# A change to a kernel

A Trainium2 kernel in raw Bass. Each change is traced through the code before it is run; then its result is given, and at the end why.

## The inputs

From the reference program:

~~~python
kernel_name = 'mk_xattn_seq_d4_seqx_r4_b0dc74'
~~~

The reference program's inputs, by name, type and shape:

~~~text
x: float32 [4, 512, 512]
ctx_2048: float32 [4, 1024, 512]
mask_BxS2_bf1: bool [4, 1024]
L0_xattn_ln1_w: float32 [512]
L0_xattn_ln1_b: float32 [512]
L0_xattn_ln2_w: float32 [512]
L0_xattn_ln2_b: float32 [512]
L0_xattn_maa_x: float32 [512]
L0_xattn_maa_w1: float32 [512, 160]
L0_xattn_maa_w2: float32 [5, 32, 512]
L0_xattn_maa_stack: float32 [5, 512]
L0_xattn_time_decay: float32 [512]
L0_xattn_decay_w1: float32 [512, 64]
L0_xattn_decay_w2: float32 [64, 512]
L0_xattn_faaaa: float32 [32, 16]
L0_xattn_Wr: float32 [512, 512]
L0_xattn_Wk: float32 [512, 512]
L0_xattn_Wv: float32 [512, 512]
L0_xattn_Wg: float32 [512, 512]
L0_xattn_Wo: float32 [512, 512]
L0_xattn_gn_w: float32 [512]
L0_xattn_gn_b: float32 [512]
L0_xattn_ffn_maa_k: float32 [512]
L0_xattn_ffn_maa_r: float32 [512]
L0_xattn_ffn_Wk: float32 [512, 512]
L0_xattn_ffn_Wr: float32 [512, 512]
L0_xattn_ffn_Wv: float32 [512, 512]
L1_xattn_ln1_w: float32 [512]
L1_xattn_ln1_b: float32 [512]
L1_xattn_ln2_w: float32 [512]
L1_xattn_ln2_b: float32 [512]
L1_xattn_maa_x: float32 [512]
L1_xattn_maa_w1: float32 [512, 160]
L1_xattn_maa_w2: float32 [5, 32, 512]
L1_xattn_maa_stack: float32 [1, 5, 512]
L1_xattn_time_decay: float32 [512]
L1_xattn_td_w1: float32 [512, 64]
L1_xattn_td_w2: float32 [64, 512]
L1_xattn_u: float32 [32, 16, 1]
L1_xattn_Wr: float32 [512, 512]
L1_xattn_Wk: float32 [512, 512]
L1_xattn_Wv: float32 [512, 512]
L1_xattn_Wg: float32 [512, 512]
L1_xattn_Wo: float32 [512, 512]
L1_xattn_gn_w: float32 [512]
L1_xattn_gn_b: float32 [512]
L1_xattn_ffn_maa_k: float32 [512]
L1_xattn_ffn_maa_r: float32 [512]
L1_xattn_Wfk: float32 [512, 512]
L1_xattn_Wfr: float32 [512, 512]
L1_xattn_Wfv: float32 [512, 512]
L2_xattn_ln1_w: float32 [512]
L2_xattn_ln1_b: float32 [512]
L2_xattn_ln2_w: float32 [512]
L2_xattn_ln2_b: float32 [512]
L2_xattn_maa_x: float32 [512]
L2_xattn_maa_w1: float32 [512, 160]
L2_xattn_maa_w2: float32 [5, 32, 512]
L2_xattn_maa_stack: float32 [1, 5, 512]
L2_xattn_time_decay: float32 [512]
L2_xattn_td_w1: float32 [512, 64]
L2_xattn_td_w2: float32 [64, 512]
L2_xattn_u: float32 [32, 16, 1]
L2_xattn_Wr: float32 [512, 512]
L2_xattn_Wk: float32 [512, 512]
L2_xattn_Wv: float32 [512, 512]
L2_xattn_Wg: float32 [512, 512]
L2_xattn_Wo: float32 [512, 512]
L2_xattn_gn_w: float32 [512]
L2_xattn_gn_b: float32 [512]
L2_xattn_ffn_maa_k: float32 [512]
L2_xattn_ffn_maa_r: float32 [512]
L2_xattn_Wfk: float32 [512, 512]
L2_xattn_Wfr: float32 [512, 512]
L2_xattn_Wfv: float32 [512, 512]
L3_xattn_Wq: float32 [512, 512]
L3_xattn_Wk: float32 [512, 512]
L3_xattn_Wv: float32 [512, 512]
L3_xattn_Wo: float32 [512, 512]
L3_xattn_ln_gamma: float32 [512]
L3_xattn_ln_beta: float32 [512]
L3_xattn_gate: float32 [1]
~~~

## The kernel

This version passes the check below. Parts that the changes do not touch are left out, as marked.

~~~python
from contextlib import ExitStack
import numpy as np
import concourse.bass as bass
from concourse import mybir
F32 = mybir.dt.float32
F32R = mybir.dt.float32r
U8 = mybir.dt.uint8
ALU = mybir.AluOpType
ACT = mybir.ActivationFunctionType
AX_X = mybir.AxisListType.X
P = 128
LAYERS = 3
B, T, E, H = 4, 512, 512, 32
S = E // H
KT = E // P
CHUNKS = 2
TC = T // CHUNKS
COLS = B * TC
HALF = COLS // 2
HB = B // 2
DM, DD = 32, 64
STREAMS = 5
EPS = 1e-5
JH = 8
STEPS = S + 1
AH = 16
AD = E // AH
SK = 1024
ST = SK // P
TT = T // P
HPT = P // AD
SCALE = AD ** -0.5
SQ = SK // 4
# ... lines 34 to 36 left out
SLOT = KT * E
WK, WV, WR, WG, WO, WFR, WFK, WFV = range(8)
NW = 8
NSLOT = 2
SLOT_LOADS = NW // NSLOT
ORDER = ["k", "v", "r", "w", "g"]
FAN = {"k": 0, "w": 1, "v": 2, "r": 3, "g": 4}
M_MIX, M_ACC, M_MEAN1, M_RSTD1, M_WFV, M_CHUNK = 0, 40, (48, 49, 50, 51), (55, 57), 68, 76
M_WO, M_MEAN2, M_RSTD2 = (52, 53, 54, 56, 58, 61, 62, 64), (59, 60, 65, 66), (63, 67)
J_W1, J_PROJ, J_GSUM, J_GVAR, J_VAR1, J_WFK, J_CHUNK = 0, 4, 48, 49, (50, 51), 62, 70
J_VAR2, J_WFR = (52, 54), (53, 55, 56, 57, 58, 59, 60, 61)
MIX_AHEAD = 12
G_STEPS = (0, 0, 0, 4, 8, 12, 16, 20)
G_OUT = (0, 1, 2, 4, 8, 12, 15, 19)
RING = 4
GQ = 4
J_AT = {"k": J_PROJ, "v": J_PROJ + 8, "r": J_PROJ + 16, "td": J_PROJ + 24, "w": J_PROJ + 28, "g": J_PROJ + 36}
CONSTS = 5
X_STORED = 16 * (1 + 2 * LAYERS * CHUNKS)
UNITS = KT * TT
Q_PART, K_PART = (0, 0, 1, 1), (0, 1, 0, 1)
A_VAR, A_T, A_PER = 0, 1, 1 + HPT * UNITS
A_HEAD = HPT * UNITS
def projected(step):
    j, part = step // TT, step % TT
    tiles = [("k", j + 1, part)] if part < 2 and j + 1 < KT else []
    return tiles + ([("q", j + 2)] if part == 1 and j + 2 < KT else [])
D_ORDER = [("mean", 0), ("mean", 1), ("q", 0), ("q", 1), ("rstd", 0), ("rstd", 1), ("k", 0, 0), ("k", 0, 1)] + [("v", st) for st in range(ST)]
for _step in range(UNITS + 2):
    D_ORDER += [("out", _step - 2)] if _step >= 2 else []
    D_ORDER += [("t", _step - 1, h) for h in range(HPT)] if 1 <= _step <= UNITS else []
    D_ORDER += projected(_step)
D_ORDER += [("wo", m) for m in range(KT)]
D_AT = {tile: n for n, tile in enumerate(D_ORDER)}
D_PER = len(D_ORDER)
class Count:
    def __init__(self, sem, per, credit=0):
        self.sem, self.per, self.credit, self.n = sem, per, credit, 0
    def inc(self, instruction, by=1):
        self.n += by
        instruction.then_inc(self.sem, by)
    def at(self, turn, n):
        return turn * self.per + (n + self.credit)
    def close(self):
        assert self.n == self.per, (self.sem, self.n, self.per)
def build(nc, a):
    ctx = ExitStack()
    with ctx:
        mem = ctx.enter_context(nc.sbuf_tensor("mem", [P, 4096 * 6], F32))
        psum = ctx.enter_context(nc.psum_tensor("psum", [P, 8, 512], F32))
        def sb(name, shape, dt=F32):
            return ctx.enter_context(nc.sbuf_tensor(name, shape, dt))
        def sem(name):
            return ctx.enter_context(nc.semaphore(name))
        def view(at, pattern=None, size=None, **dims):
            v = mem[:, at:at + size] if at < 4096 * 6 else mem2[:, at - 4096 * 6:at - 4096 * 6 + size]
            return v.rearrange(pattern, **dims) if pattern else v
# ... lines 94 to 109 left out
        with nc.sbuf_tensor("mem2", [P, 22840], F32) as mem2:
            pass
        side = ctx.enter_context(nc.sbuf_tensor("side", [P, 3 * 4096], F32))
        rest = ctx.enter_context(nc.sbuf_tensor("rest", [P, 22840 - 3 * 4096], F32))
        x = view(0, "p (k b t) -> p k b t", 4096, k=KT, b=B)
        hm = {s: view(4096 + 4096 * n, "p (i t) -> p i t", 4096, i=S) for n, s in enumerate("krwvg")}
        rr = view(4096 * 2, "p (m c) -> p m c", 4096, m=KT)
        x_new = view(4096 * 2, "p (k b t) -> p k b t", 4096, k=KT, b=B)
        kk = view(4096 * 1, "p (m c) -> p m c", 4096, m=KT)
        th_a = view(4096 * 5, None, COLS)
        th_b = view(4096 * 5 + COLS, None, COLS)
        tdh = view(4096 * 5 + 2 * COLS, None, COLS)
        xl = view(4096 * 3, "p (k b t) -> p k b t", 4096, k=KT, b=B)
        xl_sq = view(4096 * 1, "p (k b t) -> p k b t", 4096, k=KT, b=B)
        A = 4096 * 6
# ... lines 125 to 127 left out
        ROW = JH * (TC + 1)
        kv_flat = [view(A + ROW * n, None, ROW) for n in range(4)]
        s_flat = view(A + 8224, None, ROW)
        wt_flat = [view(A + at, None, ROW) for at in (10280, 16688)]
        kv = [t.rearrange("p (j t) -> p j t", j=JH) for t in kv_flat]
        s_ext = s_flat.rearrange("p (j t) -> p j t", j=JH)
        wt = [t.rearrange("p (j t) -> p j t", j=JH) for t in wt_flat]
        kr2 = view(A + 16688, "p (i t) -> p i t", JH * TC, i=JH)
        ruk = view(A + 16432, None, TC)
        ruk2 = view(4096 * 5 + 3 * COLS, "p (n t) -> p n t", 2 * TC, n=2)
        std = [ruk, view(A + 16688, None, TC)]
        att = hm["v"]
        gd = view(A, "p (j t) -> p j t", 4096, j=S)
        gsq = view(A + 4096, "p (j t) -> p j t", 4096, j=S)
        ogc = view(A + 4096, "p (k b t) -> p k b t", 4096, k=KT, b=B)
        gsum = view(A + 12336, None, TC)
        gstd = view(A + 12336 + TC, None, TC)
        R = A + 18744
        ring = [view(R + SLOT * n, None, SLOT) for n in range(NSLOT)]
        def par(at, n=0):
            return pars[:, at + n:at + n + 1]
        def par1(at, n=0):
            return pars1[:, at + n:at + n + 1]
        def bank_m(n):
            return psum[:, n % RING, :]
        def bank_j(n):
            return psum[:, RING + n % RING, :]
# ... lines 155 to 166 left out
        m_free = Count(sem("m_free"), M_CHUNK, RING)
        j_full = Count(sem("j_full"), J_CHUNK, J_CHUNK)
        j_free = Count(sem("j_free"), J_CHUNK, RING)
        layer_set = sem("layer_set")
# ... lines 171 to 177 left out
        lmix_ready = Count(sem("lmix_ready"), 2)
        mix_ready = Count(sem("mix_ready"), 2 * STREAMS)
        w_ready = Count(sem("w_ready"), 8)
        ruk_step = Count(sem("ruk_step"), 7)
# ... lines 182 to 193 left out
        first_m_full = Count(sem("first_m_full"), 6)
        first_m_free = Count(sem("first_m_free"), 6, RING)
        first_j_full = Count(sem("first_j_full"), 2)
        first_j_free = Count(sem("first_j_free"), 2, RING)
        first_sq = Count(sem("first_sq"), 2)
        first_rstd = Count(sem("first_rstd"), 2)
        first_xn = Count(sem("first_xn"), 2 * (KT - 1))
        first_xa = Count(sem("first_xa"), 2 * KT)
        first_sx = Count(sem("first_sx"), 2 * KT)
        j_end = {s: J_AT["td"] + 4 if s == "w" else J_AT[s] + 8 for s in ORDER}
        used_by = [(j_full, J_AT["k"] + 8), (j_full, J_AT["v"] + 8), (j_full, J_AT["r"] + 8), (j_full, J_AT["g"] + 8),
                   (m_full, M_WO[-1] + 1), (j_full, J_WFR[-1] + 1), (j_full, J_WFK + 8), (m_full, M_WFV + 8)]
        class Norm:
            def __init__(self, turn, m, j, halves, channels, tiles, halves0, channels0, src, diff, squares):
                self.turn, self.src, self.diff, self.squares = turn, src, diff, squares
                self.m_full, self.m_free = m
                self.j_full, self.j_free = j
                self.sq, self.rstd = halves
                self.xn, self.xa, self.sx = channels
                self.mean, self.spread, self.var = tiles
                self.halves0, self.channels0 = halves0, channels0
            def half_at(self, n):
                return self.halves0 + n + 1
            def channel_at(self, n, k):
                return self.channels0 + KT * n + k + 1
            def xn_at(self, n, k):
                return self.halves0 * (KT - 1) + (KT - 1) * n + k + 1
        def norm1(it):
            return Norm(it, (m_full, m_free), (j_full, j_free), (sq_ready, rstd_ready), (xn_ready, xa_ready, sx_ready), (M_MEAN1, M_RSTD1, J_VAR1),
                        0, 2 * KT, xl, xl, xl_sq)
        def norm2(it):
            return Norm(it, (m_full, m_free), (j_full, j_free), (sq_ready, rstd_ready), (xn_ready, xa_ready, sx_ready), (M_MEAN2, M_RSTD2, J_VAR2),
                        2, 0, x, mix[0], mix[1])
        def norm_first():
            return Norm(0, (first_m_full, first_m_free), (first_j_full, first_j_free), (first_sq, first_rstd), (first_xn, first_xa, first_sx),
                        ((0, 1, 2, 3), (4, 5), (0, 1)), 0, 0, xl, xl, xl_sq)
# ... lines 230 to 275 left out
        def bank_a(n):
            return psum[:, 4 + n % 2, :]
        def bank_d(n):
            return psum[:, 6 + n % 2, :]
        def banks_s(n):
            return psum[:, 2 * (n % 2):2 * (n % 2) + 2, :]
        part_order = [tile for tile in D_ORDER if tile[0] in "kq"]
        def part(tile, n):
            if tile[0] == "k":
                return k_part[n][:, tile[2] * 512:tile[2] * 512 + 512]
            return q_part[tile[1] % 2][n]
        def sides(b, e):
            return b * (16 * 2 * HPT * HPT * (KT // 2)) + 16 * 2 * HPT * HPT * (e // 2 + 1)
        def half(t, n):
            return t[:, :, HB * n:HB * n + HB, :]
        def half2(t, n):
            return half(t, n).rearrange("p k b t -> p k (b t)")
        def over(t, n):
            return t.rearrange("p (o c) -> p o c", o=1).broadcast_to((P, n, t.shape[1]))
        def kv_free(engine, it, step):
            if step >= 4:
                jh, n = (step - 4) // STEPS, (step - 4) % STEPS
                if n == S:
                    engine.wait_ge(m_full.sem, m_full.at(it, M_ACC + RING * jh + RING))
                else:
                    engine.wait_ge(acc_done.sem, acc_done.at(it, jh * S + n + 1))
        block = ctx.enter_context(nc.Block())
        @block.sync
        def _(sp):
# ... lines 305 to 307 left out
            def x_half(to, chunk, n):
                return to[chunk].rearrange("p (k b t) -> p k b t", k=KT, b=B)[:, :, HB * n:HB * n + HB, :]
# ... lines 310 to 316 left out
            def load_context(b):
                sp.dma_start(an.rearrange("p k s -> p (k s)"), a["ctx"][bass.ds(b, 1), :, :].rearrange("o p n -> (o p) n")).then_inc(cx_loaded, 16)
            def load_mask(b):
                sp.dma_start(mask_u, a["mask"][bass.ds(b, 1), :].broadcast_to((P, SK))).then_inc(mask_loaded, 16)
            def layer_traffic(layer, last):
                after = None if last else sp.snap(layer + 1)
                for chunk in range(CHUNKS):
                    it = layer * CHUNKS + chunk if last else sp.snap(layer * CHUNKS + chunk)
                    def load_weight(n):
                        tiles, end = used_by[n - NSLOT] if n >= NSLOT else used_by[n - NSLOT + NW]
                        sp.wait_ge(tiles.sem, tiles.at(it, end if n >= NSLOT else end - tiles.per))
                        src = a["big"][layer, n] if last else a["big"][bass.ds(layer, 1), n, :, :].rearrange("o p n -> (o p) n")
                        sp.dma_start(ring[n % NSLOT], src).then_inc(slot_loaded[n % NSLOT], 16)
                    if chunk == CHUNKS - 1:
                        sp.wait_ge(lmix_ready.sem, lmix_ready.at(it, 2))
                        if last:
                            sp.sem_inc(pars1_loaded, 16)
                        else:
                            sp.dma_start(pars1[:], a["pars1"][bass.ds(after, 1), :, :].rearrange("o p n -> (o p) n")).then_inc(pars1_loaded, 16)
                    for n in range(WO + 1):
                        load_weight(n)
                        if n == WG and chunk == CHUNKS - 1 and not last:
                            sp.wait_ge(j_full.sem, j_full.at(it, J_AT["w"] + 8))
                            sp.dma_start(small[:], a["small"][bass.ds(after, 1), :, :].rearrange("o p n -> (o p) n")).then_inc(small_loaded, 16)
                    load_weight(WFR)
                    sp.wait_ge(scan_set.sem, scan_set.at(it, 2 * S))
                    for n in range(2):
                        sp.dma_start(half(xl, n), x_half(a["xs"], 1 - chunk, n)).then_inc(xl_loaded[n], 16)
                    for n in range(GQ):
                        sp.wait_ge(og_ready.sem, og_ready.at(it, n + 1))
                        j = slice(S // GQ * n, S // GQ * (n + 1))
                        sp.dma_start(a["og"][:, j, :], att[:, j, :]).then_inc(og_stored, 16)
                    sp.wait_ge(og_stored, it * (16 * GQ) + 16 * GQ)
                    for b in range(B):
                        sp.dma_start(ogc[:, :, b, :], a["og"].rearrange("(b k h) j t -> b (h j) k t", b=B, k=KT)[b]).then_inc(og_loaded[b // HB], 16)
                    load_weight(WFK)
                    load_weight(WFV)
                    if chunk == CHUNKS - 1 and not last:
                        sp.wait_ge(fmix_ready.sem, fmix_ready.at(it, 4))
                        sp.dma_start(pars[:], a["pars"][bass.ds(after, 1), :, :].rearrange("o p n -> (o p) n")).then_inc(pars_loaded, 16)
                    if chunk == CHUNKS - 1 and last:
                        sp.wait_ge(xa_ready.sem, xa_ready.at(it, xa_ready.per))
                        sp.wait_ge(og_loaded[1], (it + 1) * (16 * HB))
                        for n in range(4):
                            sp.dma_start(at_w[n].rearrange("p k e -> p (k e)"), a["at_w"][n]).then_inc(at_loaded, 16)
                        sp.dma_start(lnp[:], a["at_ln"]).then_inc(at_loaded, 16)
# ... lines 363 to 373 left out
            def load_x(to, b, loaded):
                for c in range(CHUNKS):
                    sp.dma_start(to[:, :, c * TC:(c + 1) * TC],
                                 a["xs"][c].rearrange("p (k b t) -> p k b t", k=KT, b=B)[:, :, bass.ds(b, 1), :].rearrange("p k o t -> p k (o t)")).then_inc(loaded, 16)
# ... lines 378 to 380 left out
            def side_by_side(b, e):
                sp.wait_ge(d_free.sem, d_free.at(b, D_AT["k", e, 1] + 1))
                for g in range(HPT):
                    for h in range(HPT):
                        to, of = slice(AD * g, AD * g + AD), slice(AD * h, AD * h + AD)
                        sp.dma_start(k_side[e % 2][to, h, :], k_part[K_PART[g]][of, :]).then_inc(side_loaded[e % 2], 16)
                        sp.dma_start(q_side[e % 2][to, h, :], q_part[e % 2][Q_PART[g]][of, :]).then_inc(side_loaded[e % 2], 16)
# ... lines 388 to 407 left out
        def _(pe):
# ... lines 409 to 412 left out
            def norm_tile(norm, n):
                pe.wait_ge(norm.m_free.sem, norm.m_free.at(norm.turn, n + 1 - RING))
                return bank_m(n)
            def means(norm, n):
                for b in range(HB * n, HB * n + HB):
                    t = norm_tile(norm, norm.mean[b])
                    for k in range(KT):
                        last = mm(t[:, 0:TC], ones[:], norm.src[:, k, b, :], start=k == 0, stop=k == KT - 1)
                    norm.m_full.inc(last)
            def variances(norm, n):
                pe.wait_ge(norm.sq.sem, norm.sq.at(norm.turn, norm.half_at(n)))
                pe.wait_ge(norm.j_free.sem, norm.j_free.at(norm.turn, norm.var[n] + 1 - RING))
                t = bank_j(norm.var[n])
                for k in range(KT):
                    for q in range(P // H):
                        last = mm(t[H * q:H * q + H, 0:TC], ones[:, 0:H], norm.squares[:, k, HB * n + q % HB, :], start=k == 0, stop=k == KT - 1, skip_group_check=True)
                norm.j_full.inc(last)
            def spread(norm, n):
                pe.wait_ge(norm.rstd.sem, norm.rstd.at(norm.turn, norm.half_at(n)))
                t = norm_tile(norm, norm.spread[n])
                for o in range(HB):
                    last = mm(t[:, o * TC:(o + 1) * TC], pick[:, o, :], std[n], start=True, stop=True, skip_group_check=True)
                norm.m_full.inc(last)
# ... lines 436 to 443 left out
            with pe.Fori(0, LAYERS) as layer:
                with pe.Fori(0, CHUNKS) as chunk:
                    it = pe.snap(layer * CHUNKS + chunk)
                    def tile_m(n):
                        pe.wait_ge(m_free.sem, m_free.at(it, n + 1 - RING))
                        return bank_m(n)
                    def tile_j(n):
                        pe.wait_ge(j_free.sem, j_free.at(it, n + 1 - RING))
                        return bank_j(n)
                    def weight(n):
                        pe.wait_ge(slot_loaded[n % NSLOT], it * (16 * SLOT_LOADS) + 16 * (n // NSLOT + 1))
                        return ring[n % NSLOT]
                    pe.wait_ge(small_loaded, layer * 16 + 16)
                    def first_factor(n, part):
                        pe.wait_ge(lmix_ready.sem, lmix_ready.at(it, n + 1))
                        t = tile_j(J_W1 + 2 * n + part)
                        for k in range(KT):
                            last = mm(t, w1[:, k, DM * part:DM * part + P], half2(mix[1], n)[:, k, :], start=k == 0, stop=k == KT - 1)
                        j_full.inc(last)
                    def second_factor(q, n, k):
                        f = FAN[ORDER[q]]
                        if q == 0 and k == 0:
                            pe.wait_ge(j_free.sem, j_free.at(it, J_W1 + 2 * n + 2))
                        t = tile_m(M_MIX + 8 * q + 4 * n + k)
                        cols = slice(n * HALF, (n + 1) * HALF)
                        m_full.inc(mm(t, w2[:, f, P * k:P * k + P], (th_a if f < 4 else th_b)[:, cols], start=True, stop=True))
                    def second_factors(first, end):
                        for n in range(first, end):
                            second_factor(n // 8, n % 8 // KT, n % KT)
                    first_factor(0, 0)
                    first_factor(0, 1)
                    first_factor(1, 0)
                    second_factors(0, KT)
                    first_factor(1, 1)
                    second_factors(KT, MIX_AHEAD)
                    def project(q, s, pair):
                        t = tile_j(J_AT[s] + pair)
                        for o in range(2):
                            i, cols = 2 * pair + o, slice(o * TC, (o + 1) * TC)
                            if s == "w":
                                for b in range(B):
                                    last = mm(t[H * b:H * b + H, cols], td2[:, i, :], tdh[:, b * TC:(b + 1) * TC], start=True, stop=True)
                            else:
                                for k in range(KT):
                                    for b in range(B):
                                        last = mm(t[H * b:H * b + H, cols], w[:, k, i, :], mix[q % 2][:, k, b, :], start=k == 0, stop=k == KT - 1,
                                                  skip_group_check=True)
                        j_full.inc(last)
                    for q, s in enumerate(ORDER):
                        pe.wait_ge(mix_ready.sem, mix_ready.at(it, 2 * q + 2))
                        if s == "w":
                            for b in range(B):
                                t = tile_j(J_AT["td"] + b)
                                for k in range(KT):
                                    last = mm(t[:, 0:TC], td1[:, k, :], mix[q % 2][:, k, b, :], start=k == 0, stop=k == KT - 1)
                                j_full.inc(last)
                        else:
                            w = weight({"k": WK, "v": WV, "r": WR, "g": WG}[s]).rearrange("p (k i h) -> p k i h", k=KT, i=S)
                        for pair in range(S // 2 if s != "g" else 0):
                            if s == "w" and pair == 0:
                                pe.wait_ge(j_free.sem, j_free.at(it, J_AT["td"] + 4))
                            project(q, s, pair)
                            ahead = MIX_AHEAD + 8 * q + pair
                            second_factors(ahead, min(ahead + 1, 8 * STREAMS))
                    def position_sums(jh):
                        for j in range(JH * jh, JH * jh + JH):
                            if j % 2 == 0:
                                pe.wait_ge(m_free.sem, m_free.at(it, M_ACC + j // 2 + 1))
                            last = mm(bank_j(J_GSUM)[:, 0:TC], ident[:], att[:, j, :], start=j == 0, stop=j == S - 1, skip_group_check=True)
                        if jh == 1:
                            j_full.inc(last)
                    for jh in range(2):
                        tile_m(M_ACC + RING * jh + RING - 1)
                        for n in range(STEPS):
                            step = jh * STEPS + n
                            for pair in range(S // 2):
                                if G_STEPS[pair] == step:
                                    project(STREAMS - 1, "g", pair)
                            if step == 2 * STEPS - 4:
                                tile_j(J_GSUM)
                                position_sums(0)
                            pe.wait_ge(rs_ready.sem, rs_ready.at(it, step + 1))
                            for c in range(RING):
                                last = mm(bank_m(M_ACC + RING * jh + c), ident[:], kv[step % 4][:, 2 * c:2 * c + 2, 0:TC], start=n == 0, stop=n == STEPS - 1)
                                if n == STEPS - 1:
# ... lines 529 to 532 left out
                    pe.wait_ge(xl_loaded[0], it * 16 + 32)
                    means(norm, 0)
                    position_sums(1)
                    t = tile_j(J_GVAR)
                    for n in range(GQ):
                        pe.wait_ge(gn_act.sem, gn_act.at(it, n + 1))
                        for j in range(S // GQ * n, S // GQ * (n + 1)):
                            last = mm(t[:, 0:TC], ident[:], gsq[:, j, :], start=j == 0, stop=j == S - 1)
                    j_full.inc(last)
                    pe.wait_ge(xl_loaded[1], it * 16 + 32)
                    means(norm, 1)
                    wo_l = weight(WO).rearrange("p (k e) -> p k e", k=KT)
                    def output(n):
                        c, m = n // KT, n % KT
                        if m == 0:
                            pe.wait_ge(og_loaded[c], it * (16 * HB) + 16 * HB)
                        t = tile_m(M_WO[n])
                        for k in range(KT):
                            last = mm(t, wo_l[:, k, P * m:P * m + P], half2(ogc, c)[:, k, :], start=k == 0, stop=k == KT - 1)
                        m_full.inc(last)
# ... lines 553 to 598 left out
                def tile_d(n):
                    pe.wait_ge(d_free.sem, d_free.at(b, n + 1 - 2))
                    return bank_d(n)
                def tile_a(n):
                    pe.wait_ge(a_free.sem, a_free.at(b, n + 1 - 2))
                    return bank_a(n)
# ... lines 605 to 610 left out
                def project_tile(tile):
                    t = tile_d(D_AT[tile])
                    e = tile[1]
                    for k in range(KT):
                        if tile[0] == "k":
                            last = mm(t, wk[:, k, P * e:P * e + P], an[:, k, tile[2] * 512:tile[2] * 512 + 512], start=k == 0, stop=k == KT - 1)
                        else:
                            last = mm(t, wq[:, k, P * e:P * e + P], xq[:, k, :], start=k == 0, stop=k == KT - 1)
                    d_full.inc(last)
# ... lines 620 to 642 left out
                def scores(u, h):
                    e, q = u // TT, u % TT
                    if q == 0 and h == 0:
                        pe.wait_ge(side_loaded[e % 2], sides(b, e))
                    pe.wait_ge(s_free.sem, s_free.at(b, HPT * u + h + 1 - 2))
                    t = banks_s(HPT * u + h)
                    for sh in range(2):
                        last = mm(t[:, sh, :], q_side[e % 2][:, h, P * q:P * q + P].bitcast(F32R), k_side[e % 2][:, h, sh * 512:sh * 512 + 512].bitcast(F32R),
                                  start=True, stop=True)
                    s_full.inc(last)
                def transposed(u, h):
                    if h == 0:
                        pe.wait_ge(diag_ready.sem, diag_ready.at(b, u + 1))
                    for n, (t, full) in enumerate(((tile_a(A_T + HPT * u + h), a_full), (None, d_full))):
                        if n == 1:
                            t = tile_d(D_AT["t", u, h])
                        for o in range(4):
                            st = 4 * n + o
                            last = mm(t[:, P * o:P * o + P], probs[u % 2][:, h, P * st:P * st + P], diag[:, h, :], start=True, stop=True, skip_group_check=True)
                        full.inc(last)
                def weighted(u):
                    pe.wait_ge(a_free.sem, a_free.at(b, A_T + HPT * u + HPT))
                    t = tile_d(D_AT["out", u])
                    pe.wait_ge(d_free.sem, d_free.at(b, D_AT["t", u, HPT - 1] + 1))
                    e = u // TT
                    for st in range(ST):
                        for h in range(HPT):
                            last = mm(t[AD * h:AD * h + AD, 0:P], vals[:, st, (HPT * e + h) * AD:(HPT * e + h + 1) * AD], probs_t[:, st, h, :],
                                      start=st == 0, stop=st == ST - 1, skip_group_check=True)
                    d_full.inc(last)
# ... lines 673 to 691 left out
        def _(act):
# ... lines 693 to 699 left out
            def squares(norm, n):
                act.wait_ge(norm.m_free.sem, norm.m_free.at(norm.turn, norm.mean[HB * n + HB - 1] + 1))
                norm.sq.inc(f(half2(norm.squares, n), half2(norm.diff, n), ACT.Square))
            def deviations(norm, n):
                act.wait_ge(norm.j_full.sem, norm.j_full.at(norm.turn, norm.var[n] + 1))
                norm.j_free.inc(f(std[n], bank_j(norm.var[n])[:, 0:TC], ACT.Sqrt, bias=eps[:]))
            def edge(which, slot):
                return edges[:, which, bass.ds(slot, 1), :].rearrange("p s (k b o) -> p (s k) b o", k=KT, o=1)
            def affine(norm, n, scale, bias):
                for k in range(KT):
                    if k < KT - 1:
                        act.wait_ge(norm.xn.sem, norm.xn.at(norm.turn, norm.xn_at(n, k)))
                    else:
                        act.wait_ge(norm.m_free.sem, norm.m_free.at(norm.turn, norm.spread[n] + 1))
                    norm.xa.inc(f(xa[:, k, HB * n:HB * n + HB, 1:TC + 1], norm.diff[:, k, HB * n:HB * n + HB, :], ACT.Identity, scale=scale(k), bias=bias(k)))
            def keep_edge(norm, which):
                act.wait_ge(norm.xa.sem, norm.xa.at(norm.turn, norm.channel_at(1, KT - 1)))
                return f(edge(which, 1), xa[:, :, :, TC:TC + 1], ACT.Copy)
# ... lines 718 to 727 left out
            with act.Fori(0, LAYERS) as layer:
# ... lines 729 to 731 left out
                with act.Fori(0, CHUNKS) as chunk:
                    it = act.snap(layer * CHUNKS + chunk)
                    def full_j(n):
                        act.wait_ge(j_full.sem, j_full.at(it, n + 1))
                        return bank_j(n)
                    slot1 = act.snap(chunk * -1 + 1)
                    it_layer = act.snap(layer + chunk)
                    for n in range(2):
# ... lines 740 to 743 left out
                        j_free.inc(f(th_b[:, cols], t, ACT.Tanh))
                    def decay(pair):
                        act.wait_ge(j_free.sem, j_free.at(it, J_AT["w"] + pair + 1))
                        w_ready.inc(f(hm["w"][:, 2 * pair:2 * pair + 2, :], hm["w"][:, 2 * pair:2 * pair + 2, :], ACT.Exp, scale=-1.0))
                    for s in ORDER[:-1]:
# ... lines 749 to 754 left out
                        for pair in range(S // 2):
                            t = full_j(J_AT[s] + pair).rearrange("p (i t) -> p i t", i=2)
                            if s == "w":
                                for o in range(2):
                                    last = f(hm["w"][:, 2 * pair + o, :], t[:, o, :], ACT.Exp, bias=par(TDEC, 2 * pair + o))
                                j_free.inc(last)
                                if pair:
                                    decay(pair - 1)
                            else:
                                j_free.inc(f(hm[s][:, 2 * pair:2 * pair + 2, :], t, ACT.Copy))
                        if s == "w":
                            decay(S // 2 - 1)
                    def set_scan(n):
                        jh, i = n // S, n % S
                        if n == 0:
                            act.wait_ge(s_saved.sem, s_saved.at(it, 0))
                            act.wait_ge(w_ready.sem, w_ready.at(it, 8))
                            act.wait_ge(mix_ready.sem, mix_ready.at(it, 2 * STREAMS))
                            act.wait_ge(ruk_step.sem, ruk_step.at(it, 7))
                        kv_free(act, it, jh * STEPS + i)
                        f(kv[(jh * STEPS + i) % 4][:, :, 0:1], s_at[:, i, JH * jh:JH * jh + JH].rearrange("p (j o) -> p j o", o=1), ACT.Copy)
                        if n >= 2:
                            act.wait_ge(scan_ready.sem, scan_ready.at(it, n - 1))
                        scan_set.inc(f(wt[n % 2][:, :, 1:TC + 1], over(hm["w"][:, i, :], JH), ACT.Copy))
                    def collect(jh):
                        for c in range(RING):
                            act.wait_ge(m_full.sem, m_full.at(it, M_ACC + RING * jh + c + 1))
                            m_free.inc(f(att[:, JH * jh + 2 * c:JH * jh + 2 * c + 2, :].rearrange("p j t -> p (j t)"), bank_m(M_ACC + RING * jh + c), ACT.Copy))
                    set_scan(0)
                    set_scan(1)
                    for n in range(2 * S):
                        jh, i = n // S, n % S
                        act.wait_ge(scan_ready.sem, scan_ready.at(it, n + 1))
                        s_saved.inc(f(s_at[:, i, JH * jh:JH * jh + JH].rearrange("p (j o) -> p j o", o=1), s_ext[:, :, TC:TC + 1], ACT.Copy))
                        if n + 2 < 2 * S:
                            set_scan(n + 2)
                        if n in G_OUT:
                            pair = G_OUT.index(n)
                            t = full_j(J_AT["g"] + pair).rearrange("p (i t) -> p i t", i=2)
                            j_free.inc(f(hm["g"][:, 2 * pair:2 * pair + 2, :], t, ACT.Silu))
                        if n == S + 1:
                            collect(0)
                    collect(1)
                    t = full_j(J_GSUM)
                    j_free.inc(f(gsum, t[:, 0:TC], ACT.Copy, scale=-1.0 / S))
                    for n in range(GQ):
                        j = slice(S // GQ * n, S // GQ * (n + 1))
                        act.wait_ge(gn_step.sem, gn_step.at(it, n + 1))
                        gn_act.inc(f(gsq[:, j, :], gd[:, j, :], ACT.Square))
                    squares(norm1(it), 0)
                    t = full_j(J_GVAR)
                    j_free.inc(f(gstd, t[:, 0:TC], ACT.Sqrt, scale=1.0 / S, bias=eps[:]))
                    for n in range(GQ):
                        act.wait_ge(gn_step.sem, gn_step.at(it, GQ + 1 + n + 1))
                        for j in range(S // GQ * n, S // GQ * (n + 1)):
                            last = f(gd[:, j, :], gd[:, j, :], ACT.Identity, scale=par(GNW, j), bias=par(GNB, j))
                        gn_act.inc(last)
                    norm = norm1(it)
                    squares(norm, 1)
                    for n in range(2):
                        deviations(norm, n)
                    norm = norm2(it)
                    squares(norm, 0)
                    deviations(norm, 0)
                    act.wait_ge(edge_kept.sem, edge_kept.at(it, 0))
                    edge_set.inc(f(xa[:, :, :, 0:1], edge(0, chunk), ACT.Copy))
                    affine(norm, 0, lambda k: par(LN2W, k), lambda k: par(LN2B, k))
                    squares(norm, 1)
                    def feed(tiles, n, buf, fn):
                        c, m = n // KT, n % KT
                        t = full_j(tiles[n])
                        j_free.inc(f(buf[:, m, c * HALF:(c + 1) * HALF], t, fn))
                    for n in range(2 * KT):
                        if n == 1:
# ... lines 829 to 850 left out
                def full_a(n):
                    act.wait_ge(a_full.sem, a_full.at(b, n + 1))
                    return bank_a(n)
                def square(sh):
                    cols = slice(sh * 512, sh * 512 + 512)
                    act.wait_ge(d_free.sem, d_free.at(b, D_AT["mean", sh] + 1))
                    asq_ready.inc(f(asq[:, :, cols], an[:, :, cols], ACT.Square))
                def first_part(tile):
                    act.wait_ge(d_full.sem, d_full.at(b, D_AT[tile] + 1))
                    part_ready.inc(f(part(tile, 0).bitcast(F32R), bank_d(D_AT[tile]), ACT.Copy))
# ... lines 861 to 889 left out
        def _(dve):
# ... lines 891 to 898 left out
            def centre(norm, n):
                for b in range(HB * n, HB * n + HB):
                    dve.wait_ge(norm.m_full.sem, norm.m_full.at(norm.turn, norm.mean[b] + 1))
                    norm.m_free.inc(tt(norm.diff[:, :, b, :], norm.src[:, :, b, :], over(bank_m(norm.mean[b])[:, 0:TC], KT), ALU.subtract))
            def invert(norm, n):
                dve.wait_ge(norm.j_free.sem, norm.j_free.at(norm.turn, norm.var[n] + 1))
                norm.rstd.inc(nc.vector.reciprocal(std[n], std[n]))
            def scale(norm, n):
                dve.wait_ge(norm.m_full.sem, norm.m_full.at(norm.turn, norm.spread[n] + 1))
                for k in range(KT):
                    last = tt(half2(norm.diff, n)[:, k, :], half2(norm.diff, n)[:, k, :], bank_m(norm.spread[n]), ALU.mult)
                    (norm.xn if k < KT - 1 else norm.m_free).inc(last)
            def normalise(norm):
                for n in range(2):
                    centre(norm, n)
                for n in range(2):
                    invert(norm, n)
                for n in range(2):
                    scale(norm, n)
            def shift(norm, n):
                for k in range(KT):
                    dve.wait_ge(norm.xa.sem, norm.xa.at(norm.turn, norm.channel_at(n, k)))
                    h = xa[:, k, HB * n:HB * n + HB, :]
                    norm.sx.inc(tt(half(sx, n)[:, k], h[:, :, 0:TC], h[:, :, 1:TC + 1], ALU.subtract))
            def shifted_mix(norm, to, n, factor):
                for k in range(KT):
                    dve.wait_ge(norm.sx.sem, norm.sx.at(norm.turn, norm.channel_at(n, k)))
                    last = stt(half(to, n)[:, k], half(sx, n)[:, k], factor(k), half(xa, n)[:, k, :, 1:TC + 1], ALU.mult, ALU.add)
                return last
# ... lines 928 to 933 left out
            with dve.Fori(0, LAYERS) as layer:
                with dve.Fori(0, CHUNKS) as chunk:
                    it = dve.snap(layer * CHUNKS + chunk)
                    def full_m(n):
                        dve.wait_ge(m_full.sem, m_full.at(it, n + 1))
                        return bank_m(n)
                    dve.wait_ge(pars_loaded, layer * 16 + 16)
                    for q, s in enumerate(ORDER):
                        if q >= 2:
                            dve.wait_ge(j_full.sem, j_full.at(it, j_end[ORDER[q - 2]]))
                        if s == "g":
                            dve.wait_ge(j_free.sem, j_free.at(it, J_AT["r"] + 8))
                            for ih in range(2):
                                for i in range(JH):
# ... lines 948 to 954 left out
                        for n in range(2):
# ... lines 956 to 959 left out
                            mix_ready.inc(tt(half(mix[q % 2], n), half(mix[q % 2], n), half(xa, n)[:, :, :, 1:TC + 1], ALU.add))
                    dve.wait_ge(j_full.sem, j_full.at(it, J_AT["td"] + 4))
                    ruk_step.inc(nc.vector.memset(wt[0][:, :, 0:1], 0.0))
                    dve.wait_ge(ruk_step.sem, ruk_step.at(it, 7))
# ... lines 964 to 977 left out
                    dve.wait_ge(s_saved.sem, s_saved.at(it, 2 * S))
                    dve.wait_ge(j_free.sem, j_free.at(it, J_GSUM + 1))
                    for n in range(GQ):
                        j = slice(S // GQ * n, S // GQ * (n + 1))
                        gn_step.inc(tt(gd[:, j, :], att[:, j, :], over(gsum, S // GQ), ALU.add))
                    norm = norm1(it)
                    centre(norm, 0)
                    dve.wait_ge(j_free.sem, j_free.at(it, J_GVAR + 1))
                    gn_step.inc(nc.vector.reciprocal(gstd, gstd))
                    dve.wait_ge(gn_step.sem, gn_step.at(it, GQ + 1))
# ... lines 988 to 995 left out
                    def residual(n):
                        c, m = n // KT, n % KT
                        if m == 0:
                            dve.wait_ge(x_loaded[c], it * 16 + 16)
                        t = full_m(M_WO[n])
                        m_free.inc(tt(half2(x, c)[:, m, :], half2(x, c)[:, m, :], t, ALU.add))
                    def feed_mix(to, at, n):
                        fmix_ready.inc(shifted_mix(norm, to, n, lambda k: par(at, k)))
# ... lines 1004 to 1027 left out
                    feed_mix(mix[0], FMR, 1)
                    dve.wait_ge(j_full.sem, j_full.at(it, J_VAR2[1] + 1))
                    feed_mix(mix[1], FMK, 0)
                    feed_mix(mix[1], FMK, 1)
                    norm = norm1(it)
                    for n in range(2):
                        shift(norm, n)
                    dve.wait_ge(j_full.sem, j_full.at(it, J_WFK + 8))
                    for n in range(2):
                        lmix_ready.inc(shifted_mix(norm, mix[1], n, lambda k: par1(MAAX, k)))
# ... lines 1038 to 1051 left out
                def full_d(n):
                    dve.wait_ge(d_full.sem, d_full.at(b, n + 1))
                    return bank_d(n)
# ... lines 1055 to 1058 left out
                def second_part(tile):
                    n = part_order.index(tile)
                    dve.wait_ge(part_ready.sem, part_ready.at(b, n + 1))
                    d_free.inc(tt(part(tile, 1).bitcast(F32R), bank_d(D_AT[tile]), part(tile, 0).bitcast(F32R).bitcast(F32), ALU.subtract))
# ... lines 1063 to 1113 left out
        def _(pool):
# ... lines 1115 to 1117 left out
            with pool.Fori(0, LAYERS) as layer:
                with pool.Fori(0, CHUNKS) as chunk:
                    it = pool.snap(layer * CHUNKS + chunk)
                    pool.wait_ge(j_free.sem, j_free.at(it, J_AT["v"] + 8))
                    pool.wait_ge(mix_ready.sem, mix_ready.at(it, 2 * STREAMS))
                    for n in range(2 * S):
                        jh, i = n // S, n % S
# ... lines 1125 to 1127 left out
                    for c in range(2):
                        for m in range(KT):
                            pool.wait_ge(j_free.sem, j_free.at(it, J_WFK + KT * c + m + 1))
                            t = kk[:, m, c * HALF:(c + 1) * HALF]
                            kk_ready.inc(nc.gpsimd.tensor_tensor(t, t, t, ALU.mult))
                    for c in (kv_ready, kk_ready):
                        c.close()
def kernel(**inputs):
    import concourse.bacc as bacc
    from concourse.bass_utils import run_bass_kernel_spmd
    def arr(name):
        return np.asarray(inputs[name])
    def cols(v):
        return np.reshape(v, (KT, P)).T
    def per_head(v):
        return np.tile(np.reshape(v, (H, S)), (B, 1))
    def channel_major(wt):
        n = wt.shape[1]
        return wt.reshape(KT, P, n).transpose(1, 0, 2).reshape(P, KT * n)
    def by_position(wt):
        return wt.reshape(wt.shape[0], H, S).transpose(0, 2, 1).reshape(wt.shape[0], E)
# ... lines 1149 to 1151 left out
        def p(key):
            return arr(f"L{n}_xattn_{name.get(key, key)}")
# ... lines 1154 to 1170 left out
    arrays = {
# ... lines 1172 to 1182 left out
        "gate": np.tile(arr("L3_xattn_gate").reshape(1, 1), (P, 1)),
# ... lines 1184 to 1186 left out
    aps = {k: nc.dram_tensor(f"{k}_dram", v.shape, mybir.dt.from_np(v.dtype), kind="ExternalInput").ap() for k, v in arrays.items()}
    aps["og"] = nc.dram_tensor("og_dram", (B * H, S, TC), F32).ap()
    aps["xs"] = nc.dram_tensor("xs_dram", (CHUNKS, P, KT * COLS), F32).ap()
    aps["out"] = nc.dram_tensor("out_dram", (B, P, KT * T), F32, kind="ExternalOutput").ap()
# ... lines 1191 to 1195 left out
~~~

## The check

Each version is built for the chip and then run in the instruction-level simulator with its race detector on. The run must end, and the outputs must be finite and agree with the reference within bounds. A version can fail by a data race, a semaphore race, a deadlock, NaN or inf, wrong values, a read of memory that it has not written, or a refusal by the build. The simulator fills memory that was never written with NaN and refuses most reads of bytes that still belong to an earlier tile.

## Change 1, to the kernel above

~~~diff
--- before.py
+++ after.py
@@ -43,14 +43,15 @@
 FAN = {"k": 0, "w": 1, "v": 2, "r": 3, "g": 4}
 M_MIX, M_ACC, M_MEAN1, M_RSTD1, M_WFV, M_CHUNK = 0, 40, (48, 49, 50, 51), (55, 57), 68, 76
 M_WO, M_MEAN2, M_RSTD2 = (52, 53, 54, 56, 58, 61, 62, 64), (59, 60, 65, 66), (63, 67)
-J_W1, J_PROJ, J_GSUM, J_GVAR, J_VAR1, J_WFK, J_CHUNK = 0, 4, 48, 49, (50, 51), 62, 70
+J_W1, J_PROJ, J_GSUM, J_GVAR, J_VAR1, J_WFK, J_CHUNK = 0, 4, 46, 47, (50, 51), 62, 70
 J_VAR2, J_WFR = (52, 54), (53, 55, 56, 57, 58, 59, 60, 61)
 MIX_AHEAD = 12
-G_STEPS = (0, 0, 0, 4, 8, 12, 16, 20)
-G_OUT = (0, 1, 2, 4, 8, 12, 15, 19)
+G_STEPS = (0, 0, 0, 8, 16, 24)
+G_OUT = (0, 1, 2, 9, 16, 24)
 RING = 4
 GQ = 4
-J_AT = {"k": J_PROJ, "v": J_PROJ + 8, "r": J_PROJ + 16, "td": J_PROJ + 24, "w": J_PROJ + 28, "g": J_PROJ + 36}
+J_G = (40, 41, 42, 43, 44, 45, 48, 49)
+J_AT = {"k": J_PROJ, "v": J_PROJ + 8, "r": J_PROJ + 16, "td": J_PROJ + 24, "w": J_PROJ + 28}
 CONSTS = 5
 X_STORED = 16 * (1 + 2 * LAYERS * CHUNKS)
 UNITS = KT * TT
@@ -200,8 +201,8 @@
         first_xn = Count(sem("first_xn"), 2 * (KT - 1))
         first_xa = Count(sem("first_xa"), 2 * KT)
         first_sx = Count(sem("first_sx"), 2 * KT)
-        j_end = {s: J_AT["td"] + 4 if s == "w" else J_AT[s] + 8 for s in ORDER}
-        used_by = [(j_full, J_AT["k"] + 8), (j_full, J_AT["v"] + 8), (j_full, J_AT["r"] + 8), (j_full, J_AT["g"] + 8),
+        j_end = {s: J_AT[s] + 8 for s in ORDER[:STREAMS - 2]}
+        used_by = [(j_full, J_AT["k"] + 8), (j_full, J_AT["v"] + 8), (j_full, J_AT["r"] + 8), (j_full, J_G[-1] + 1),
                    (m_full, M_WO[-1] + 1), (j_full, J_WFR[-1] + 1), (j_full, J_WFK + 8), (m_full, M_WFV + 8)]
         class Norm:
             def __init__(self, turn, m, j, halves, channels, tiles, halves0, channels0, src, diff, squares):
@@ -338,7 +339,6 @@
                         if n == WG and chunk == CHUNKS - 1 and not last:
                             sp.wait_ge(j_full.sem, j_full.at(it, J_AT["w"] + 8))
                             sp.dma_start(small[:], a["small"][bass.ds(after, 1), :, :].rearrange("o p n -> (o p) n")).then_inc(small_loaded, 16)
-                    load_weight(WFR)
                     sp.wait_ge(scan_set.sem, scan_set.at(it, 2 * S))
                     for n in range(2):
                         sp.dma_start(half(xl, n), x_half(a["xs"], 1 - chunk, n)).then_inc(xl_loaded[n], 16)
@@ -349,8 +349,8 @@
                     sp.wait_ge(og_stored, it * (16 * GQ) + 16 * GQ)
                     for b in range(B):
                         sp.dma_start(ogc[:, :, b, :], a["og"].rearrange("(b k h) j t -> b (h j) k t", b=B, k=KT)[b]).then_inc(og_loaded[b // HB], 16)
-                    load_weight(WFK)
-                    load_weight(WFV)
+                    for n in (WFR, WFK, WFV):
+                        load_weight(n)
                     if chunk == CHUNKS - 1 and not last:
                         sp.wait_ge(fmix_ready.sem, fmix_ready.at(it, 4))
                         sp.dma_start(pars[:], a["pars"][bass.ds(after, 1), :, :].rearrange("o p n -> (o p) n")).then_inc(pars_loaded, 16)
@@ -477,7 +477,7 @@
                     first_factor(1, 1)
                     second_factors(KT, MIX_AHEAD)
                     def project(q, s, pair):
-                        t = tile_j(J_AT[s] + pair)
+                        t = tile_j(J_G[pair] if s == "g" else J_AT[s] + pair)
                         for o in range(2):
                             i, cols = 2 * pair + o, slice(o * TC, (o + 1) * TC)
                             if s == "w":
@@ -516,7 +516,7 @@
                         tile_m(M_ACC + RING * jh + RING - 1)
                         for n in range(STEPS):
                             step = jh * STEPS + n
-                            for pair in range(S // 2):
+                            for pair in range(len(G_STEPS)):
                                 if G_STEPS[pair] == step:
                                     project(STREAMS - 1, "g", pair)
                             if step == 2 * STEPS - 4:
@@ -539,6 +539,8 @@
                         for j in range(S // GQ * n, S // GQ * (n + 1)):
                             last = mm(t[:, 0:TC], ident[:], gsq[:, j, :], start=j == 0, stop=j == S - 1)
                     j_full.inc(last)
+                    for pair in range(len(G_STEPS), S // 2):
+                        project(STREAMS - 1, "g", pair)
                     pe.wait_ge(xl_loaded[1], it * 16 + 32)
                     means(norm, 1)
                     wo_l = weight(WO).rearrange("p (k e) -> p k e", k=KT)
@@ -780,6 +782,9 @@
                         for c in range(RING):
                             act.wait_ge(m_full.sem, m_full.at(it, M_ACC + RING * jh + c + 1))
                             m_free.inc(f(att[:, JH * jh + 2 * c:JH * jh + 2 * c + 2, :].rearrange("p j t -> p (j t)"), bank_m(M_ACC + RING * jh + c), ACT.Copy))
+                    def gate_out(pair):
+                        t = full_j(J_G[pair]).rearrange("p (i t) -> p i t", i=2)
+                        j_free.inc(f(hm["g"][:, 2 * pair:2 * pair + 2, :], t, ACT.Silu))
                     set_scan(0)
                     set_scan(1)
                     for n in range(2 * S):
@@ -789,10 +794,8 @@
                         if n + 2 < 2 * S:
                             set_scan(n + 2)
                         if n in G_OUT:
-                            pair = G_OUT.index(n)
-                            t = full_j(J_AT["g"] + pair).rearrange("p (i t) -> p i t", i=2)
-                            j_free.inc(f(hm["g"][:, 2 * pair:2 * pair + 2, :], t, ACT.Silu))
-                        if n == S + 1:
+                            gate_out(G_OUT.index(n))
+                        if n == S:
                             collect(0)
                     collect(1)
                     t = full_j(J_GSUM)
@@ -809,6 +812,8 @@
                         for j in range(S // GQ * n, S // GQ * (n + 1)):
                             last = f(gd[:, j, :], gd[:, j, :], ACT.Identity, scale=par(GNW, j), bias=par(GNB, j))
                         gn_act.inc(last)
+                        if n < 2:
+                            gate_out(len(G_STEPS) + n)
                     norm = norm1(it)
                     squares(norm, 1)
                     for n in range(2):
~~~

### Trace

1. The diff, in order.
- Constants: J_GSUM and J_GVAR become 46 and 47. J_G gives the g tiles as 40..45, 48, 49. G_STEPS and G_OUT shrink to six entries, and J_AT loses "g".
- j_end keeps only k, v, r. The release of WG becomes `J_G[-1] + 1` = 50.
- SP: `load_weight(WFR)` moves from before the xl loads to after the og loads.
- PE: `project` takes its bank from J_G, the step loop runs six pairs, and pairs 6 and 7 are projected after the GVAR `j_full.inc`.
- ACT: `gate_out` is added, with pairs 0..5 in the scan. `collect(0)` moves from n == 17 to n == 16, and pairs 6 and 7 are gated inside the Identity loop.

2. Tile numbering. PE issues g 40, 41, 42 at step 0, then 43 at step 8, 44 at 16 and 45 at 24. GSUM 46 comes at step 2*17-4 = 30, then GVAR 47, g 48, g 49, VAR1 50 and 51. ACT frees in the order 40..45 (n = 0, 1, 2, 9, 16, 24), gsum 46, gstd 47, `gate_out` 48 and 49, then `deviations` 50 and 51. Both orders match and the total stays 70, so `close()` holds. Banks: 48 % 4 = 0 was tile 44's, and 49 % 4 = 1 was tile 45's; `tile_j` waits for 45 and 46 tiles freed.

3. j_end: the DVE reads `j_end[ORDER[q - 2]]` for q = 2, 3, 4, that is k, v, r. All three keys exist with the old values. Closed.

4. Can the scan lock up? At n = 9 ACT needs tile 43, which PE issues before step 8's matmuls and which needs only tile 39 freed. At n = 16 ACT has seen scan_ready 17, has already increased s_saved to 17 and run `set_scan(18)`. Its kv_free covers step 19 and needs acc_done 16, which is step 15. Tile 44 then needs only PE past step 15. At n = 24 tile 45 needs PE past step 23, which is scan 22. None waits for a later ACT instruction.

5. `collect(0)` at n = 16 waits for `M_ACC + c + 1`, filled at PE step 16 after rs_ready 17. The producer of step 16's kv contents is in lines left out (964-977). If that producer follows scan 17, that scan has set_scan(17) from n = 15 and s_saved 17 already given. No printed line closes a cycle. PE step 17 needs m_free from this collect, which now comes earlier.

6. Weights. WG is slot 1, and so is WFR. The WFR load waits for j_full 50, which is tile 49 complete, so WG is not overwritten under pairs 6 and 7. SP reaches this wait after issuing xl and og, and PE's path to tile 49 needs xl_loaded[0] and gn_act only. No cycle.

7. hm["g"], the destination of `gate_out(6)` and `gate_out(7)`: i = 12..15 lie at 4096*5 + 3072 up to 4096*6, exactly ruk2. The write moves later than n = 15 and 19, so the older reads of ruk2 gain room. The gating reader on DVE is in lines left out (988-995). Quarter 3 would be covered if it waits for gn_act GQ + 4, since ACT increments that after both gates on a strict FIFO queue.

8. What do pairs 6 and 7 read? `mm(..., w[:, k, i, :], mix[q % 2][:, k, b, :])` with q = 4 reads mix[0], all k and b, 4*4*256 = 4096 words. Its life now extends past GVAR. Which bytes are these? The definition is left out (lines 125-127), so the printed layout has to locate it.
- SBUF has 208 KiB usable per partition by the Trainium skill's page on SBUF, which is 53248 words. mem takes 24576 and mem2's range 22840, leaving 5832. w2 is indexed with five factors of 512 columns, 2560 words in fp32. A separate 4096-word mix[0] beside it would need 6656. It does not fit, so mix[0] is in mem or mem2.
- In the passing code the g projections read mix[0] at steps up to 20, amid the scan. Then x holds mem 0..4096 and the five hm blocks hold the rest of mem.
- In mem2, kv takes A+0..8224, s_flat ..10280, wt[0] ..12336, ruk 16432..16688, wt[1] 16688..18744, and the ring 18744..22840. The only gap is A+12336..A+16432, exactly 4096 words. mix[0] is therefore there.

9. Now the writers in that range: `gsum = view(A + 12336, None, TC)` and `gstd = view(A + 12336 + TC, None, TC)`. These are mix[0][:, 0, 0, :] and mix[0][:, 0, 1, :]. Before the change every g projection was complete before GSUM was even issued, so the reuse was sound.

10. Trace of iteration 0 after the change. ACT waits for j_full 47 and writes gsum over k = 0, b = 0. DVE uses gsum, ACT squares into gsq, and PE sums them into tile 47 with `j_full.inc(last)`. PE then runs `project(4, "g", 6)`, whose waits are j_free for tile 44 (met at n = 16) and slot_loaded (met long before). Meanwhile ACT, released by j_full 48, runs `f(gstd, t[:, 0:TC], ACT.Sqrt, ...)`, writing A+12592..A+12848. PE reads those words for k = 0, b = 1 in tiles 48 and 49.

11. Is there an order between the gstd write and the PE read? The write waits only for tile 47, earlier than the read. The read would need j_free 48 or gn_step GQ + 1, and PE waits for neither. Tile 49 waits only for tile 45 freed. The DVE `reciprocal(gstd, gstd)` follows the ACT write and is equally unordered with the PE reads. This is a race in every iteration. The gsum overwrite is ordered through gn_act, but it makes the batch 0 gate of pairs 6 and 7 wrong as well.

12. norm2 also writes mix[0] as `diff`, but its centre waits for m_full of mean2, issued by PE after tile 49. The Trainium skill states that MATMULs complete in program order, so that access closes.

13. Forecast: counters, banks and weight slots hold. The late projections read mix[0] after its first 512 words became gsum and gstd. The gstd write and the reads of tile 48 have no wait between them, so a data race should be reported first. Wrong gate values would follow at the final comparison. The remaining doubt is the unprinted definition of mix, fixed here by arithmetic.

Verdict before the run: it fails with a data race (chance of passing: 5 in 100).

### Result

The version failed with a data race.

~~~text
RaceCondition: Single-core race (core 0)
WRITE(mem2) without proper synchronization with prior op READ(mem2) which is PE instruction #1326, but this WRITE is only synchronized with PE instructions through #1324.
Prior Instruction I-2547 :  PE Matmult out=[dt.float32@psum_set+133120:[[4096, 32], [1, 256]]] in=[dt.float32@mem2_set+12592:[[22840, 128], [1, 256]], dt.float32@mem2_set+21176:[[22840, 128], [1, 32]]] start_tensor_calc=True stop_tensor_calc=False tile_size=(128, 32) tile_position=(0, 32) 
Current Instruction I-5748 : ACT Activation wait:S[j_full]>=R[Activation_tmp_5745] out=[dt.float32@mem2_set+12592:[[22840, 128], [1, 256]]] in=[dt.float32@psum_set+3584:[[4096, 128], [1, 256]], dt.float32@eps_set:[[1, 128], [1, 1]], 0.0625, 0] func=ActivationFunctionType.Sqrt  update:S[j_free]++1
~~~

## Trying a fix

Steps 9 to 11 found this fault. READ I-2547 is pair 6's matmul at mem2 word 12592, mix[0] for k = 0, b = 1. WRITE I-5748 is ACT's Sqrt into gstd there, ordered after PE #1324 but not #1326. Both statistics must leave mix[0].

~~~diff
--- before.py
+++ after.py
@@ -142,6 +142,6 @@
         gsq = view(A + 4096, "p (j t) -> p j t", 4096, j=S)
         ogc = view(A + 4096, "p (k b t) -> p k b t", 4096, k=KT, b=B)
-        gsum = view(A + 12336, None, TC)
-        gstd = view(A + 12336 + TC, None, TC)
+        gsum = view(A + 16688 + TC, None, TC)
+        gstd = view(A + 16688 + 2 * TC, None, TC)
         R = A + 18744
         ring = [view(R + SLOT * n, None, SLOT) for n in range(NSLOT)]
~~~

Words 16944 to 17456 lie in wt[1], beyond std[1] and below the ring, so mix[0] stays whole. ACT has waited for scan_ready 32 before writing gsum. The next kr2 and wt[1] uses overwrite the statistics only in the following turn. The new risk is column 0 of wt[1], which likely is cleared each turn because kr2 overwrites it too. The gate reader in the left-out lines is the other doubt. Chance of passing: 86 in 100.

The patched version passed the check.

The run confirms that the kernel passes with both statistics in `wt[1]`; the patched version was not run on a chip. The patch cures the fault: it adds no wait and gives up no overlap and no part of the change. The two views moved together, so neither move was tested alone. The forecast's "only in the following turn" and its column 0 argument lean on left-out lines, which the pass supports but does not print.

## Why change 1 failed

The rule is the message's: a write by one engine must be synchronised with every earlier read of its bytes by another engine. A wait on a matmul's count covers that matmul and those before it, not ones issued later. Before the change, all readers came first, so the count covered them.

A chip would be harmed. The Trainium skill's architecture overview calls unsynchronised concurrent access a real hazard. By the code, `gsum` would replace its words before the late reads whatever the timing (not run).

The trace in hindsight. The forecast was right. Steps 8 to 11 decided it: the 4096-word gap at A+12336, then the Sqrt that waits only for tile 47. Step 6 is false in "PE's path to tile 49 needs xl_loaded[0] and gn_act only": `position_sums` and `means` also wait on `m_free`, and `tile_j` waits on `j_free`. Step 7 is false in "exactly ruk2": `ruk2` has size `2 * TC`, so it covers 4096*5 + 3072 to 4096*5 + 3584, which is i = 12 and 13 (pair 6) only; pair 7's half is not `ruk2`. Step 10 is false in counting slot_loaded among the waits of `project`: that wait is in `weight`, called earlier. Step 13 is false in "after its first 512 words became gsum and gstd": only the `gsum` write is ordered before the late reads, while the `gstd` write may land before or after them, as step 11 shows. The race is unaffected by any of these. Steps 5, 7 and 8 leaned on left-out lines. The message settles step 8, since batch 1 of `mix[0]` starts at 12592; the patched version closes step 5's deadlock doubt and step 7's doubt about the gating reader in the simulator. Step 11's second fault, `gsum` over batch 0, is absent from the patched version because the same hunk moves it.

To carry over. When instructions are moved later in a kernel with hand-placed views, recompute the address range of every operand they read and check each scratch view in that range for a write that now falls before or beside the read.
